# A change to a kernel

A Trainium2 kernel in raw Bass. Each change is traced through the code before it is run; then its result is given, and at the end why.

## The inputs

From the reference program:

~~~python
kernel_name = 'mk_adj_preln_d4_adj_r2_d4ff24'
~~~

The reference program's inputs, by name, type and shape:

~~~text
x: float32 [16, 512, 128]
adj: float32 [512, 512]
L0_gnn_Wp: float32 [128, 128]
L0_gnn_bp: float32 [128]
L0_gnn_a_src: float32 [128]
L0_gnn_a_dst: float32 [128]
L0_gnn_gat_g: float32 [128]
L0_gnn_gat_b: float32 [128]
L0_gnn_eps: float32 [1]
L0_gnn_W1: float32 [128, 128]
L0_gnn_b1: float32 [128]
L0_gnn_mlp_g: float32 [128]
L0_gnn_mlp_b: float32 [128]
L0_gnn_W2: float32 [128, 128]
L0_gnn_b2: float32 [128]
L1_gnn_W: float32 [2, 128, 128]
L1_gnn_e: float32 [1, 128]
L1_gnn_bias: float32 [128]
L2_gnn_weight: float32 [3, 1, 128, 128]
L2_gnn_bias: float32 [1, 1, 128]
L3_gnn_others_weight: float32 [128, 128]
L3_gnn_self_weight: float32 [128, 128]
L3_gnn_att_weight: float32 [256, 1]
~~~

## The kernel

This version passes the check below. Parts that the changes do not touch are left out, as marked.

~~~python
from contextlib import ExitStack
import concourse.bass as bass
from concourse import mybir
P = 128
ALU = mybir.AluOpType
ACT = mybir.ActivationFunctionType
F32 = mybir.dt.float32
F16 = mybir.dt.float16
AX_X = mybir.AxisListType.X
FLOAT_MIN = -3.4028234663852886e38
NEG_BIG = -9.0e15
LN_EPS = 1e-5
WS = 64.0
def build(nc, x, adj, Wp, bp, a_src, a_dst, gat_g, gat_b, eps, W1, b1, mlp_g, mlp_b, W2, b2,
          L1_W, L1_e, L1_bias, L2_weight, L2_bias, L3_others, L3_self, L3_att, out):
    B, N, D = x.shape
    T = N // P
    H = N // 2
    TH = T // 2
    assert D == P and N == 512 and L1_e.shape[1] == P
    WP, WZ, WO2, L1A, L1B, L2A, L2B, L2C, L3O, L3S = range(10)
    (R_BP, R_ASRC, R_ADST, R_GG, R_GB, R_B1, R_MG, R_MB, R_B2, R_L1, R_L2, R_A1, R_A2) = range(13)
    with ExitStack() as ctx:
        def sb(name, shape, dt=F32):
            return ctx.enter_context(nc.sbuf_tensor(name, shape, dt))
        def ps(name, shape=(P, 512), dt=F32):
            return ctx.enter_context(nc.psum_tensor(name, list(shape), dt))
# ... lines 28 to 31 left out
        pair_mask = sb("pair_mask", [P, T, H])
# ... lines 33 to 35 left out
        gin_t = sb("gin_t", [P, 2, T, N], F16)
# ... lines 37 to 44 left out
        mlp_col = sb("mlp_col", [P, 2])
        e_last = sb("e_last", [P, 1])
        eps1 = sb("eps1", [P, 1])
        ident = sb("ident", [P, P])
        ident16 = sb("ident16", [P, P], F16)
        ones = sb("ones", [P, P])
# ... lines 51 to 58 left out
        def area(at, per_part, inner):
            return work[:, at:at + per_part * inner].rearrange("p (a b) -> p a b", b=inner)
        wk1, wk2, wk3 = (area(k * T * N, T, N) for k in range(3))
        m_t, p_g, p_g2 = (area(k * T * P, T, P) for k in range(3))
        p_te, p_e = (area(3 * T * P + k * T * H, T, H) for k in range(2))
        rest = 3 * T * P + 2 * T * H
        p_lv = area(rest, 2, H)
        p_h, p_g2hl = (work[:, rest + k * T * P:rest + (k + 1) * T * P].bitcast(F16)
                       .rearrange("p (h t d) -> p h t d", h=2, t=T) for k in (1, 2))
        p_hT = work[:, rest + 3 * T * P:rest + 4 * T * P].bitcast(F16).rearrange("p (h n) -> p h n", h=2)
        assert rest + 4 * T * P <= 3 * T * N
        tri = sb("tri", [P, P])
        kcol = sb("kcol", [P, 1])
        krow = sb("krow", [P, P])
        small = sb("small", [P, 16, T])
        pick_t = sb("pick_t", [P, T, P], F16)
        q16 = sb("q16", [P, T, N], F16)
        norms = {"s": 1, "g": 2, "m": 2, "p": 1}
        stats = {k: sb(f"{k}_stats", [P, T, 6]) for k in norms}
        mv = {k: sb(f"{k}_mv", [P, T, 2]) for k in norms}
        rstd = {k: sb(f"{k}_rstd", [P, 4, T]) for k in norms}
        y = {k: sb(f"{k}_y", [P, T, P]) for k in norms}
        s_fT = sb("s_fT", [P, 2, N], F16)
        s_h1 = sb("s_h1", [P, T, P])
        s_s = sb("s_s", [P, 6, T])
        s_t = sb("s_t", [P, T, N])
        s_e = sb("s_e", [P, T, N])
        g_s = sb("g_s", [P, 2, T])
        g_pt = sb("g_pt", [P, T, N])
        g_y2 = sb("g_y2", [P, T, P])
        g_hg = sb("g_hg", [P, T, P])
        g_hghl = sb("g_hghl", [P, 2, T, P], F16)
        g_fT = sb("g_fT", [P, 2, N], F16)
        g_z = sb("g_z", [P, T, P])
        m_h = sb("m_h", [P, 2, T, P], F16)
        m_hT = sb("m_hT", [P, 2, N], F16)
# ... lines 95 to 98 left out
        bank = [ps(f"bank{i}") for i in range(8)]
        def halves(b):
            return b[:, :].bitcast(F16).rearrange("p (h n) -> p h n", h=2)
        pair_view = bank[7][:].rearrange("p (i c) -> p c i", c=2)
        names = """adj_loaded w_loaded rows_loaded x0_loaded x_loaded consts waits_passed
            pool_chain dve_chain adj_turned w_hi score_weights biases row_counts row_starts pick_ready picked
            edge_values spread edge_max edge_exp att_rows att_turned degrees degree_roots d_diag d_spread
            lap_rows lap_turned lap_cols lap_squared prepared
            s_turned s_hi s_lo s_rows s_src s_proj s_h1 s_max s_step s_negmax s_relu s_lrelu s_exp
            g_turned g_weighed g_recip g_recip2 g_heads g_v1 g_v2 g_gain g_shift g_hg g_hghi g_hglo
            g_sum g_hi g_lo g_z g_zturned g_zr g_zhi g_zlo g_out g_t x1_done
            m_hi m_lo m_off m_off_hi m_off_lo m_own m_own_hi m_own_lo m_mix x2_done
            m_lap m_lap_hi m_lap_lo m_cheb m_cheb_hi m_cheb_lo m_turned m_hT m_mix3 m_relu x3_done
            p_hi p_lo p_turned p_hT p_vec p_tenth p_lv p_vcol p_wtenth p_lw p_g p_max p_step p_negmax
            p_late p_exp p_recip p_gs p_g2 p_g2hi p_g2lo p_out x4_done out_stored""".split()
        for k in norms:
            names += [f"{k}_stats", f"{k}_mv", f"{k}_var", f"{k}_rstd", f"{k}_y"]
        S = {n: ctx.enter_context(nc.semaphore(n)) for n in names}
        block = ctx.enter_context(nc.Block())
        def flat(ap):
            return ap.rearrange("p t d -> p (t d)")
        def row4(r):
            return rows[:, r:r + 1, :].broadcast_to([P, T, P])
        def node_view(dram):
            return dram.rearrange("(t p) d -> p t d", p=P)
        def since(eng, sem, q, per, k):
            if isinstance(q, int) and per * q + k <= 0:
                return
            eng.wait_ge(sem, per * q + k)
        def since_apart(eng, sem, q, per, k):
            since(eng, sem, q, per, k)
            if not isinstance(q, int):
                eng.sem_inc(S["waits_passed"], 1)
        def normed(eng, stage, what, q, k):
            since(eng, S[f"{stage}_{what}"], q, norms[stage], k + 1)
        AHEAD = {n: k for k, names_ in (
            (3, "x_stats x_apply x_turn x_low score_rows score_src project scores negmax exp"),
            (2, "weigh weigh2 heads heads_stats heads_apply gat_out gat_low gin gin_low mlp_in mlp_stats mlp_apply "
                "mlp_turn mlp_low mlp_out"),
            (1, "l2_stats l2_apply l2_high l2_low off off_low own own_low l2_out l3_stats l3_apply l3_high l3_low "
                "lap lap_low cheb cheb_low l3_turn l3_out l3_add"),
            (0, "l4_stats l4_apply l4_high l4_low l4_turn pair_rows pair_lrelu pair_feats pair_cols pair_mask pair_max "
                "pair_exp pair_sums pair_scale late_high late_low l4_out")) for n in names_.split()}
        ORDER = {
            "pool": """l4_stats l2_stats x_stats heads_stats gat_out gat_low l3_stats scores mlp_stats late_high
                  mlp_low late_low l3_add""".split(),
            "act": """l4_high l2_high l4_turn off own x_turn pair_rows gat_out pair_cols project l3_high gin pair_exp
                  lap cheb scores late_high l3_turn exp l3_out mlp_turn""".split(),
            "dve": """l4_stats l2_stats weigh x_stats l4_apply l2_apply weigh2 x_apply l4_low l2_low heads_stats x_low
                  heads_apply off_low own_low pair_lrelu l2_out score_src l3_stats pair_mask l3_apply pair_max
                  l3_low gin_low lap_low cheb_low pair_sums pair_scale scores mlp_stats mlp_apply negmax l4_out
                  mlp_out""".split(),
            "pe": """weigh weigh2 heads l4_turn off own x_turn pair_rows pair_feats l2_out score_rows pair_cols
                  project gin lap cheb mlp_in l3_turn l3_out mlp_turn l4_out mlp_out""".split(),
        }
        LAST = 3
        def run(eng, order, step, prepare):
            for i in range(-LAST, 0):
                for k in range(4):
                    prepare(4 * (i + LAST) + k) if i < 2 - LAST and k < 1 else None
                for name in order:
                    if i + AHEAD[name] >= 0:
                        step(name, i + AHEAD[name])
                for k in range(1, 4):
                    prepare(4 * (i + LAST) + k) if i < 2 - LAST else None
            with eng.Fori(0, B - LAST) as i:
                for name in order:
                    step(name, i + AHEAD[name])
            for i in range(B - LAST, B):
                for name in order:
                    if i + AHEAD[name] < B:
                        step(name, i + AHEAD[name])
        @block.sync
        def _(sp):
# ... lines 173 to 185 left out
        def _(pool):
            def bcast(v):
                return v.rearrange("(o d) -> o d", o=1).broadcast_to([P, v.shape[0]])
# ... lines 189 to 193 left out
            pool.dma_start(e_col[:], L1_e.rearrange("o k -> k o")).then_inc(S["rows_loaded"], 16)
            pool.dma_start(mlp_col[:, 0:1], mlp_g.rearrange("(d o) -> d o", o=1)).then_inc(S["rows_loaded"], 16)
            pool.dma_start(mlp_col[:, 1:2], mlp_b.rearrange("(d o) -> d o", o=1)).then_inc(S["rows_loaded"], 16)
            pool.dma_start(e_last[:], L1_e[0:1, P - 1:P].broadcast_to([P, 1])).then_inc(S["rows_loaded"], 16)
            pool.dma_start(eps1[:], eps.rearrange("(o d) -> o d", o=1).broadcast_to([P, 1])).then_inc(
                S["rows_loaded"], 16)
            n = 0
            def link(ins):
                nonlocal n
                n += 1
                ins.then_inc(S["pool_chain"], 1)
                pool.wait_ge(S["pool_chain"], n)
# ... lines 206 to 214 left out
            pool.iota(krow[:], pattern=[[1, P]], base=0, channel_multiplier=0,
                      allow_small_or_imprecise_dtypes=True)
            pool.tensor_copy(ident16[:], ident[:]).then_inc(S["consts"], 1)
            def root(q, stage, k, eps_=LN_EPS):
                normed(pool, stage, "mv", q, k)
                if not isinstance(q, int):
                    pool.sem_inc(S["waits_passed"], 1)
                pool.tensor_scalar(rstd[stage][:, 0], mv[stage][:, :, 1], eps_, None, ALU.add).then_inc(
                    S[f"{stage}_var"], 1)
                normed(pool, stage, "var", q, k)
                pool.tensor_tensor(rstd[stage][:, 1], rstd[stage][:, 0], mhalf[:], ALU.pow).then_inc(
                    S[f"{stage}_rstd"], 1)
            def step(name, q):
                if name == "x_stats":
                    root(q, "s", 0)
                elif name == "scores":
                    for t in range(T):
                        since(pool, S["s_relu"], q, T, t + 1)
                        pool.tensor_tensor(s_e[:, t], s_e[:, t], s_t[:, t], ALU.add).then_inc(S["s_lrelu"], 1)
                elif name == "heads_stats":
                    since(pool, S["g_recip"], q, 1, 1)
                    pool.tensor_tensor(g_s[:, 1], g_s[:, 0], g_s[:, 0], ALU.mult).then_inc(S["g_recip2"], 1)
                    since(pool, S["g_recip2"], q, 1, 1)
                    normed(pool, "g", "mv", q, 0)
                    pool.tensor_tensor(rstd["g"][:, 2], mv["g"][:, :, 1], g_s[:, 1], ALU.mult).then_inc(S["g_v1"], 1)
                    since_apart(pool, S["g_v1"], q, 1, 1)
                    pool.tensor_scalar(rstd["g"][:, 0], rstd["g"][:, 2], LN_EPS, None, ALU.add).then_inc(
                        S["g_var"], 1)
                    normed(pool, "g", "var", q, 0)
                    pool.tensor_tensor(rstd["g"][:, 3], rstd["g"][:, 0], mhalf[:], ALU.pow).then_inc(S["g_v2"], 1)
                    since(pool, S["g_v2"], q, 1, 1)
                    pool.tensor_tensor(rstd["g"][:, 1], rstd["g"][:, 3], g_s[:, 0], ALU.mult).then_inc(
                        S["g_rstd"], 1)
                elif name == "gat_out":
                    normed(pool, "g", "y", q, 0)
                    pool.tensor_tensor(g_y2[:], y["g"][:], row4(R_GG), ALU.mult).then_inc(S["g_gain"], 1)
                    since(pool, S["g_gain"], q, 1, 1)
                    pool.tensor_tensor(g_y2[:], g_y2[:], row4(R_GB), ALU.add).then_inc(S["g_shift"], 1)
                elif name == "gat_low":
                    since(pool, S["g_hghi"], q, 1, 1)
                    pool.tensor_tensor(g_hghl[:, 1], g_hg[:], g_hghl[:, 0], ALU.subtract).then_inc(S["g_hglo"], 1)
                elif name == "mlp_stats":
                    root(q, "g", 1, LN_EPS * WS * WS)
                elif name == "mlp_low":
                    since(pool, S["g_zhi"], q, 1, 1)
                    pool.tensor_tensor(g_fT[:, 1], flat(g_z[:]), g_fT[:, 0], ALU.subtract).then_inc(S["g_zlo"], 1)
                elif name == "l2_stats":
                    root(q, "m", 0)
                elif name == "l3_stats":
                    root(q, "m", 1)
                elif name == "l3_add":
                    since_apart(pool, S["m_relu"], q, 1, 1)
                    pool.tensor_tensor(x_all[:, q], m_t, x_all[:, q], ALU.add).then_inc(S["x3_done"], 1)
                elif name == "l4_stats":
                    root(q, "p", 0)
                elif name == "late_high":
                    since(pool, S["p_gs"], q, 1, 1)
                    pool.tensor_tensor(p_g2, p_g, p_s[:, 5].unsqueeze(2).broadcast_to([P, T, P]),
                                       ALU.mult).then_inc(S["p_g2"], 1)
                elif name == "late_low":
                    since(pool, S["p_g2hi"], q, 1, 1)
                    pool.tensor_tensor(p_g2hl[:, 1], p_g2, p_g2hl[:, 0], ALU.subtract).then_inc(S["p_g2lo"], 1)
            run(pool, ORDER["pool"], step, lambda i: None)
        @block.scalar
        def _(act):
            act.wait_ge(S["w_loaded"], 160)
            act.activation(w_hl[:, 0], w_raw[:], ACT.Copy, scale=WS).then_inc(S["w_hi"], 1)
            def prepare(i):
                if i == 3:
                    act.wait_ge(S["edge_max"], 1)
                    for t in range(T):
                        ins = act.activation(wk1[:, t], wk2[:, t], ACT.Exp, bias=small[:, 6, t:t + 1],
                                             accum_out=small[:, 7, t:t + 1])
                    ins.then_inc(S["edge_exp"], 1)
                if i == 5:
                    act.wait_ge(S["degrees"], 1)
                    act.activation(small[:, 1], small[:, 0], ACT.Sqrt).then_inc(S["degree_roots"], 1)
            def step(name, q):
                if name == "x_turn":
                    since(act, S["s_turned"], q, 1, 1)
                    act.activation(s_fT[:, 0], bank[0][:], ACT.Relu).then_inc(S["s_hi"], 1)
                elif name == "project":
                    since(act, S["s_proj"], q, 1, 1)
                    since(act, S["g_heads"], q, 1, 0)
                    act.activation(flat(s_h1[:]), bank[0][:], ACT.Copy, scale=1.0 / WS).then_inc(S["s_h1"], 1)
                elif name == "scores":
                    since(act, S["g_turned"], q, T, 0)
                    since(act, S["g_recip"], q, 1, 0)
                    since(act, S["s_src"], q, 1, 1)
                    for t in range(T):
                        since(act, S["s_max"], q, T, t + 1)
                        act.activation(s_e[:, t], s_t[:, t], ACT.Relu, bias=s_s[:, 0, t:t + 1],
                                       scale=4.0).then_inc(S["s_relu"], 1)
                elif name == "exp":
                    since(act, S["s_negmax"], q, 1, 1)
                    for t in range(T):
                        since(act, S["s_lrelu"], q, T, t + 1)
                        act.activation(s_e[:, t], s_e[:, t], ACT.Exp, bias=s_s[:, 4, t:t + 1],
                                       accum_out=s_s[:, 5, t:t + 1]).then_inc(S["s_exp"], 1)
                elif name == "gat_out":
                    since(act, S["g_shift"], q, 1, 1)
                    act.activation(g_hg[:], g_y2[:], ACT.Relu).then_inc(S["g_hg"], 1)
                    act.activation(g_hghl[:, 0], g_y2[:], ACT.Relu).then_inc(S["g_hghi"], 1)
                elif name == "gin":
                    since(act, S["g_sum"], q, 1, 1)
                    act.activation(g_fT[:, 0], bank[3][:], ACT.Copy).then_inc(S["g_hi"], 1)
                elif name == "mlp_turn":
                    since(act, S["g_zturned"], q, 1, 1)
                    act.activation(flat(g_z[:]), bank[3][:], ACT.Relu, bias=mlp_col[:, 1:2],
                                   scale=mlp_col[:, 0:1]).then_inc(S["g_zr"], 1)
                    since(act, S["g_zr"], q, 1, 1)
                    act.activation(g_fT[:, 0], flat(g_z[:]), ACT.Copy).then_inc(S["g_zhi"], 1)
                elif name in ("l2_high", "l3_high"):
                    k = 0 if name == "l2_high" else 1
                    normed(act, "m", "y", q, k)
                    act.activation(m_h[:, 0], y["m"][:], ACT.Relu).then_inc(S["m_hi"], 1)
                elif name == "off":
                    since(act, S["m_off"], q, 1, 1)
                    act.activation(m_1[:, 0], bank[4][:], ACT.Copy).then_inc(S["m_off_hi"], 1)
                elif name == "own":
                    since(act, S["m_own"], q, 1, 1)
                    act.activation(m_2[:, 0], bank[5][:], ACT.Copy).then_inc(S["m_own_hi"], 1)
                elif name == "lap":
                    since(act, S["m_lap"], q, 1, 1)
                    act.activation(m_1[:, 0], bank[4][:], ACT.Copy).then_inc(S["m_lap_hi"], 1)
                elif name == "cheb":
                    since(act, S["m_cheb"], q, 1, 1)
                    act.activation(m_2[:, 0], bank[5][:], ACT.Copy).then_inc(S["m_cheb_hi"], 1)
                elif name == "l3_turn":
                    since(act, S["m_turned"], q, 1, 1)
                    act.activation(m_hT[:], halves(bank[4]), ACT.Copy).then_inc(S["m_hT"], 1)
                elif name == "l3_out":
                    since(act, S["m_mix3"], q, 1, 1)
                    act.activation(flat(m_t), bank[5][:], ACT.Relu, scale=1.0 / WS).then_inc(S["m_relu"], 1)
                elif name == "l4_high":
                    normed(act, "p", "y", q, 0)
                    act.activation(p_h[:, 0], y["p"][:], ACT.Relu).then_inc(S["p_hi"], 1)
                elif name == "l4_turn":
                    since(act, S["p_turned"], q, 1, 1)
                    act.activation(p_hT, halves(bank[6]), ACT.Copy).then_inc(S["p_hT"], 1)
                elif name == "pair_rows":
                    since(act, S["p_vec"], q, 1, 1)
                    act.activation(p_lv, pair_view, ACT.Copy, scale=0.1).then_inc(S["p_tenth"], 1)
                elif name == "pair_cols":
                    since(act, S["p_vcol"], q, 1, 1)
                    act.activation(p_lw[:], bank[7][:, 0:2], ACT.Copy, scale=0.1).then_inc(S["p_wtenth"], 1)
                elif name == "pair_exp":
                    since(act, S["p_negmax"], q, 1, 1)
# ... lines 363 to 367 left out
                elif name == "late_high":
                    since(act, S["p_g2"], q, 1, 1)
                    act.activation(p_g2hl[:, 0], p_g2, ACT.Copy).then_inc(S["p_g2hi"], 1)
            run(act, ORDER["act"], step, prepare)
        @block.vector
        def _(dve):
            n = 0
            def link(ins, named=None):
                nonlocal n
                if named:
                    ins.then_inc(S[named], 1)
                    dve.wait_ge(S[named], 1)
                else:
                    n += 1
                    ins.then_inc(S["dve_chain"], 1)
                    dve.wait_ge(S["dve_chain"], n)
# ... lines 384 to 410 left out
            for k, r in enumerate((R_BP, R_B1, R_B2, R_L1, R_L2)):
# ... lines 412 to 416 left out
                link(dve.scalar_tensor_tensor(out=b_hi, in0=b_hi, scalar=ident[:, 0:1], in1=b_lo, op0=ALU.mult,
                                              op1=ALU.add), "biases" if k == 4 else None)
            def split(o, src):
                link(dve.tensor_copy(o[:, 0], src))
                link(dve.tensor_tensor(o[:, 1], src, o[:, 0], ALU.subtract))
            def diag_block(m, t):
                return m[:, t, t * P:(t + 1) * P]
            def prepare(i):
# ... lines 425 to 509 left out
                if i == 7:
# ... lines 511 to 515 left out
                    link(dve.memset(small[:, 15], 0.0), "prepared")
            def measure(q, stage, k, src):
                for t in range(T):
                    ins = dve.bn_stats(stats[stage][:, t], src(t))
                ins.then_inc(S[f"{stage}_stats"], 1)
                since_apart(dve, S[f"{stage}_stats"], q, norms[stage], k + 1)
                for t in range(T):
                    ins = dve.bn_aggr(mv[stage][:, t], stats[stage][:, t])
                ins.then_inc(S[f"{stage}_mv"], 1)
            def apply(q, stage, k, src):
                normed(dve, stage, "rstd", q, k)
                for t in range(T):
                    ins = dve.tensor_scalar(y[stage][:, t], src(t), mv[stage][:, t, 0:1],
                                            rstd[stage][:, 1, t:t + 1], ALU.subtract, ALU.mult)
                ins.then_inc(S[f"{stage}_y"], 1)
            def low(out_, src, hi, floor=None):
                op = ALU.max if floor is not None else ALU.mult
                return dve.scalar_tensor_tensor(out=out_, in0=src, scalar=0.0 if floor is not None else 1.0,
                                                in1=hi, op0=op, op1=ALU.subtract)
            def step(name, q):
                if name == "x_stats":
                    dve.wait_ge(S["x0_loaded" if isinstance(q, int) and q == 0 else "x_loaded"], 16)
                    measure(q, "s", 0, lambda t: x_all[:, q, t])
                elif name == "x_apply":
                    apply(q, "s", 0, lambda t: x_all[:, q, t])
                elif name == "x_low":
                    since(dve, S["s_hi"], q, 1, 1)
                    low(s_fT[:, 1], bank[0][:], s_fT[:, 0], 0.0).then_inc(S["s_lo"], 1)
                elif name == "score_src":
                    since(dve, S["s_rows"], q, 1, 1)
                    dve.tensor_scalar(s_s[:, 0], bank[0][:, 0:T], score_w[:, 5:6], 0.8, ALU.add,
                                      ALU.mult).then_inc(S["s_src"], 1)
                elif name == "scores":
                    since_apart(dve, S["s_rows"], q, 1, 1)
                    for t in range(T):
                        dve.tensor_tensor_reduce(out=s_t[:, t], in0=bank[1][:], in1=gat_mask[:, t], scale=0.2,
                                                 scalar=FLOAT_MIN, op0=ALU.add, op1=ALU.max,
                                                 accum_out=s_s[:, 1, t:t + 1]).then_inc(S["s_max"], 1)
                elif name == "negmax":
                    since(dve, S["s_src"], q, 1, 1)
                    since(dve, S["s_max"], q, T, T)
                    dve.scalar_tensor_tensor(out=s_s[:, 2], in0=s_s[:, 1], scalar=4.0, in1=s_s[:, 0],
                                             op0=ALU.mult, op1=ALU.add).then_inc(S["s_step"], 1)
# ... lines 559 to 561 left out
                    since(dve, S["s_step"], q, 2, 2)
                    dve.tensor_scalar(s_s[:, 4], s_s[:, 3], -1.0, None, ALU.mult).then_inc(S["s_negmax"], 1)
                elif name in ("weigh", "weigh2"):
                    for t in (range(TH) if name == "weigh" else range(TH, T)):
                        since(dve, S["g_turned"], q, T, t + 1)
                        dve.tensor_tensor(g_pt[:, :, t * P:(t + 1) * P],
                                          bank[2 + t % 2][:].rearrange("p (j m) -> p j m", j=T),
                                          adj_t[:, :, t * P:(t + 1) * P], ALU.mult).then_inc(S["g_weighed"], 1)
                    if name == "weigh":
                        since(dve, S["s_exp"], q, T, T)
                        dve.reciprocal(g_s[:, 0], s_s[:, 5]).then_inc(S["g_recip"], 1)
                elif name == "heads_stats":
                    since(dve, S["g_heads"], q, 1, 1)
                    measure(q, "g", 0, lambda t: bank[2][:, t * P:(t + 1) * P])
                elif name == "heads_apply":
                    apply(q, "g", 0, lambda t: bank[2][:, t * P:(t + 1) * P])
                elif name == "gin_low":
                    since(dve, S["g_hi"], q, 1, 1)
                    low(g_fT[:, 1], bank[3][:], g_fT[:, 0]).then_inc(S["g_lo"], 1)
                elif name == "mlp_stats":
                    since(dve, S["g_z"], q, 1, 1)
                    measure(q, "g", 1, lambda t: bank[2][:, t * P:(t + 1) * P])
                elif name == "mlp_apply":
                    apply(q, "g", 1, lambda t: bank[2][:, t * P:(t + 1) * P])
                elif name == "mlp_out":
                    since(dve, S["g_out"], q, 1, 1)
                    dve.scalar_tensor_tensor(out=flat(g_z[:]), in0=bank[2][:], scalar=1.0 / WS, in1=flat(g_hg[:]),
                                             op0=ALU.mult, op1=ALU.add).then_inc(S["g_t"], 1)
                    since(dve, S["g_t"], q, 1, 1)
                    dve.scalar_tensor_tensor(out=x_all[:, q], in0=g_z[:], scalar=0.0, in1=x_all[:, q],
                                             op0=ALU.max, op1=ALU.add).then_inc(S["x1_done"], 1)
                elif name in ("l2_stats", "l3_stats"):
                    k = 0 if name == "l2_stats" else 1
                    since_apart(dve, S["x1_done" if k == 0 else "x2_done"], q, 1, 1)
                    measure(q, "m", k, lambda t: x_all[:, q, t])
                elif name in ("l2_apply", "l3_apply"):
                    apply(q, "m", 0 if name == "l2_apply" else 1, lambda t: x_all[:, q, t])
                elif name in ("l2_low", "l3_low"):
                    since(dve, S["m_hi"], q, 2, 1 if name == "l2_low" else 2)
                    low(flat(m_h[:, 1]), flat(y["m"][:]), flat(m_h[:, 0]), 0.0).then_inc(S["m_lo"], 1)
                elif name == "off_low":
                    since(dve, S["m_off_hi"], q, 1, 1)
                    low(m_1[:, 1], bank[4][:], m_1[:, 0]).then_inc(S["m_off_lo"], 1)
                elif name == "own_low":
                    since(dve, S["m_own_hi"], q, 1, 1)
                    low(m_2[:, 1], bank[5][:], m_2[:, 0]).then_inc(S["m_own_lo"], 1)
                elif name == "l2_out":
                    since(dve, S["m_mix"], q, 1, 1)
                    dve.scalar_tensor_tensor(out=x_all[:, q], in0=bank[4][:].rearrange("p (t d) -> p t d", t=T),
                                             scalar=1.0 / WS, in1=x_all[:, q], op0=ALU.mult,
                                             op1=ALU.add).then_inc(S["x2_done"], 1)
                elif name == "lap_low":
                    since(dve, S["m_lap_hi"], q, 1, 1)
                    low(m_1[:, 1], bank[4][:], m_1[:, 0]).then_inc(S["m_lap_lo"], 1)
                elif name == "cheb_low":
                    since(dve, S["m_cheb_hi"], q, 1, 1)
                    low(m_2[:, 1], bank[5][:], m_2[:, 0]).then_inc(S["m_cheb_lo"], 1)
                elif name == "l4_stats":
                    since_apart(dve, S["x3_done"], q, 1, 1)
# ... lines 621 to 623 left out
                elif name == "l4_low":
                    since(dve, S["p_hi"], q, 1, 1)
                    low(flat(p_h[:, 1]), flat(y["p"][:]), flat(p_h[:, 0]), 0.0).then_inc(S["p_lo"], 1)
                elif name == "pair_lrelu":
                    since(dve, S["p_tenth"], q, 1, 1)
# ... lines 629 to 670 left out
        def _(pe):
            def turn_all(banks, src, sem):
                for j in range(T):
                    for t in range(T):
                        ins = pe.transpose(banks[j][:, t * P:(t + 1) * P], src[:, t, j * P:(j + 1) * P], ident[:])
                    ins.then_inc(sem, 1)
            pe.wait_ge(S["consts"], 1)
            pe.wait_ge(S["adj_loaded"], 16)
# ... lines 679 to 715 left out
            def mm3(o, lh, ll, rh, rl, first, last):
                pe.matmul(o, lh, rh, start=first, stop=False)
                pe.matmul(o, lh, rl, start=False, stop=False)
                return pe.matmul(o, ll, rh, start=False, stop=last)
            def by_weight(b, parts, bias=None):
                if bias is not None:
                    pe.matmul(b[:], ones16[:], bias_hl[:, bias].rearrange("p t d -> p (t d)"), start=True,
                              stop=False)
                for t in range(T):
                    c = slice(t * P, (t + 1) * P)
                    for n, (f, w) in enumerate(parts):
                        last = n == len(parts) - 1 and (bias is None or t == T - 1)
                        ins = mm3(b[:, c], f[:, 0, c], f[:, 1, c], w_hl[:, 0, w], w_hl[:, 1, w],
                                  n == 0 and bias is None, last)
                return ins
            def over_nodes(b, h, m):
                for t in range(T):
                    ins = mm3(b[:], h[:, 0, t], h[:, 1, t], m[:, 0, t], m[:, 1, t], t == 0, t == T - 1)
                return ins
            def turn_parts(b, h):
                for part in range(2):
                    for t in range(T):
                        ins = pe.transpose(halves(b)[:, part, t * P:(t + 1) * P], h[:, part, t], ident16[:])
                return ins
            def step(name, q):
                if name == "x_turn":
                    normed(pe, "s", "y", q, 0)
                    since(pe, S["s_h1"], q, 1, 0)
                    for t in range(T):
                        ins = pe.transpose(bank[0][:, t * P:(t + 1) * P], y["s"][:, t], ident[:])
                    ins.then_inc(S["s_turned"], 1)
                elif name == "score_rows":
                    since(pe, S["s_lo"], q, 1, 1)
                    since(pe, S["s_max"], q, T, 0)
                    mm3(bank[1][:], dst_hl[:, 0], dst_hl[:, 1], s_fT[:, 0], s_fT[:, 1], True, True)
                    for t in range(T):
                        c = slice(t * P, (t + 1) * P)
                        ins = mm3(bank[0][:, t:t + 1], s_fT[:, 0, c], s_fT[:, 1, c], col_hl[:, 0, 0:1],
                                  col_hl[:, 1, 0:1], True, True)
                    ins.then_inc(S["s_rows"], 1)
                elif name == "project":
                    since(pe, S["s_src"], q, 1, 1)
                    by_weight(bank[0], [(s_fT, WP)], 0).then_inc(S["s_proj"], 1)
                elif name in ("weigh", "weigh2"):
                    for t in (range(TH) if name == "weigh" else range(TH, T)):
                        since(pe, S["s_exp"], q, T, t + 1)
                        if t < 2:
                            since(pe, S["x1_done" if t == 0 else "g_zr"], q, 1, 0)
                        else:
                            since(pe, S["g_weighed"], q, T, t - 1)
                        for j in range(T):
                            ins = pe.transpose(bank[2 + t % 2][:, j * P:(j + 1) * P], s_e[:, t, j * P:(j + 1) * P],
                                               ident[:])
                        ins.then_inc(S["g_turned"], 1)
                elif name == "heads":
                    since(pe, S["g_weighed"], q, T, T)
                    since(pe, S["s_h1"], q, 1, 1)
                    for t in range(T):
                        for j in range(T):
                            ins = pe.matmul(bank[2][:, t * P:(t + 1) * P], g_pt[:, j, t * P:(t + 1) * P], s_h1[:, j],
                                            start=(j == 0), stop=(j == T - 1))
                    ins.then_inc(S["g_heads"], 1)
                elif name == "gin":
                    since(pe, S["g_hglo"], q, 1, 1)
                    over_nodes(bank[3], g_hghl, gin_t).then_inc(S["g_sum"], 1)
                elif name == "mlp_in":
                    since(pe, S["g_lo"], q, 1, 1)
                    by_weight(bank[2], [(g_fT, WZ)], 1).then_inc(S["g_z"], 1)
                elif name == "mlp_turn":
                    normed(pe, "g", "y", q, 1)
                    for t in range(T):
                        ins = pe.transpose(bank[3][:, t * P:(t + 1) * P], y["g"][:, t], ident[:])
                    ins.then_inc(S["g_zturned"], 1)
                elif name == "mlp_out":
                    since(pe, S["g_zlo"], q, 1, 1)
                    by_weight(bank[2], [(g_fT, WO2)], 2).then_inc(S["g_out"], 1)
                elif name == "off":
                    since(pe, S["m_lo"], q, 2, 1)
                    over_nodes(bank[4], m_h, att_t).then_inc(S["m_off"], 1)
                elif name == "own":
                    since(pe, S["m_lo"], q, 2, 1)
                    since(pe, S["m_relu"], q, 1, 0)
                    for t in range(T):
                        ins = mm3(bank[5][:, t * P:(t + 1) * P], m_h[:, 0, t], m_h[:, 1, t], att_d[:, 0, t],
                                  att_d[:, 1, t], True, True)
                    ins.then_inc(S["m_own"], 1)
                elif name == "l2_out":
                    since(pe, S["m_off_lo"], q, 1, 1)
                    since(pe, S["m_own_lo"], q, 1, 1)
                    by_weight(bank[4], [(m_2, L1A), (m_1, L1B)], 3).then_inc(S["m_mix"], 1)
                elif name == "lap":
                    since(pe, S["m_lo"], q, 2, 2)
                    over_nodes(bank[4], m_h, lap_t).then_inc(S["m_lap"], 1)
                elif name == "cheb":
                    since(pe, S["m_lo"], q, 2, 2)
                    over_nodes(bank[5], m_h, cheb_t).then_inc(S["m_cheb"], 1)
                elif name == "l3_turn":
                    since(pe, S["m_lap_lo"], q, 1, 1)
                    turn_parts(bank[4], m_h).then_inc(S["m_turned"], 1)
                elif name == "l3_out":
                    since(pe, S["m_hT"], q, 1, 1)
                    since(pe, S["m_cheb_lo"], q, 1, 1)
                    by_weight(bank[5], [(m_hT, L2A), (m_1, L2B), (m_2, L2C)], 4).then_inc(S["m_mix3"], 1)
                elif name == "l4_turn":
                    since(pe, S["p_lo"], q, 1, 1)
# ... lines 821 to 825 left out
                elif name == "pair_feats":
                    since(pe, S["p_hT"], q, 1, 1)
                    by_weight(bank[6], [(p_hT, L3O)]).then_inc(S["p_g"], 1)
                elif name == "pair_cols":
                    since(pe, S["p_lv"], q, 1, 1)
# ... lines 831 to 858 left out
_INS = ['x', 'adj', 'L0_gnn_Wp', 'L0_gnn_bp', 'L0_gnn_a_src', 'L0_gnn_a_dst', 'L0_gnn_gat_g', 'L0_gnn_gat_b',
# ... lines 860 to 862 left out
def kernel(**inputs):
# ... lines 864 to 869 left out
    for name in _INS:
        a = _np.ascontiguousarray(inputs[name])
        arrays[f"in_{name}_dram"] = a
        args.append(nc.dram_tensor(f"in_{name}_dram", a.shape, _mybir.dt.from_np(a.dtype), kind="ExternalInput").ap())
    shape = inputs["x"].shape
    args.append(nc.dram_tensor("out_dram", shape, _mybir.dt.float32, kind="ExternalOutput").ap())
# ... lines 876 to 879 left out
~~~

## The check

Each version is built for the chip and then run in the instruction-level simulator with its race detector on. The run must end, and the outputs must be finite and agree with the reference within bounds. A version can fail by a data race, a semaphore race, a deadlock, NaN or inf, wrong values, a read of memory that it has not written, or a refusal by the build. The simulator fills memory that was never written with NaN and refuses most reads of bytes that still belong to an earlier tile.

## Change 1, to the kernel above

~~~diff
--- before.py
+++ after.py
@@ -73,7 +73,7 @@
         small = sb("small", [P, 16, T])
         pick_t = sb("pick_t", [P, T, P], F16)
         q16 = sb("q16", [P, T, N], F16)
-        norms = {"s": 1, "g": 2, "m": 2, "p": 1}
+        norms = {"s": 1, "g": 1, "f": 1, "m": 2, "p": 1}
         stats = {k: sb(f"{k}_stats", [P, T, 6]) for k in norms}
         mv = {k: sb(f"{k}_mv", [P, T, 2]) for k in norms}
         rstd = {k: sb(f"{k}_rstd", [P, 4, T]) for k in norms}
@@ -132,26 +132,27 @@
         def normed(eng, stage, what, q, k):
             since(eng, S[f"{stage}_{what}"], q, norms[stage], k + 1)
         AHEAD = {n: k for k, names_ in (
-            (3, "x_stats x_apply x_turn x_low score_rows score_src project scores negmax exp"),
-            (2, "weigh weigh2 heads heads_stats heads_apply gat_out gat_low gin gin_low mlp_in mlp_stats mlp_apply "
-                "mlp_turn mlp_low mlp_out"),
+            (4, "x_stats x_apply x_turn x_low score_rows score_src project scores negmax exp"),
+            (3, "weigh weigh2 heads heads_stats heads_apply"),
+            (2, "gat_out gat_low gin gin_low mlp_in mlp_stats mlp_apply mlp_turn mlp_low mlp_out"),
             (1, "l2_stats l2_apply l2_high l2_low off off_low own own_low l2_out l3_stats l3_apply l3_high l3_low "
                 "lap lap_low cheb cheb_low l3_turn l3_out l3_add"),
             (0, "l4_stats l4_apply l4_high l4_low l4_turn pair_rows pair_lrelu pair_feats pair_cols pair_mask pair_max "
                 "pair_exp pair_sums pair_scale late_high late_low l4_out")) for n in names_.split()}
         ORDER = {
-            "pool": """l4_stats l2_stats x_stats heads_stats gat_out gat_low l3_stats scores mlp_stats late_high
+            "pool": """x_stats l4_stats l2_stats heads_stats scores gat_out gat_low l3_stats mlp_stats late_high
                   mlp_low late_low l3_add""".split(),
-            "act": """l4_high l2_high l4_turn off own x_turn pair_rows gat_out pair_cols project l3_high gin pair_exp
-                  lap cheb scores late_high l3_turn exp l3_out mlp_turn""".split(),
-            "dve": """l4_stats l2_stats weigh x_stats l4_apply l2_apply weigh2 x_apply l4_low l2_low heads_stats x_low
-                  heads_apply off_low own_low pair_lrelu l2_out score_src l3_stats pair_mask l3_apply pair_max
-                  l3_low gin_low lap_low cheb_low pair_sums pair_scale scores mlp_stats mlp_apply negmax l4_out
+            "act": """x_turn l4_high l2_high project scores l4_turn off own pair_rows gat_out gin pair_cols l3_high
+                  pair_exp lap cheb late_high l3_turn exp l3_out mlp_turn""".split(),
+            "dve": """x_stats l4_stats l2_stats weigh x_apply l4_apply l2_apply weigh2 x_low score_src l4_low l2_low
+                  heads_stats scores heads_apply off_low own_low pair_lrelu l2_out gin_low l3_stats pair_mask
+                  l3_apply pair_max mlp_stats mlp_apply l3_low lap_low cheb_low pair_sums pair_scale negmax l4_out
                   mlp_out""".split(),
-            "pe": """weigh weigh2 heads l4_turn off own x_turn pair_rows pair_feats l2_out score_rows pair_cols
-                  project gin lap cheb mlp_in l3_turn l3_out mlp_turn l4_out mlp_out""".split(),
+            "pe": """weigh weigh2 x_turn score_rows heads project l4_turn off own pair_rows pair_feats l2_out gin
+                  pair_cols mlp_in lap cheb l3_turn l3_out mlp_turn l4_out mlp_out""".split(),
         }
-        LAST = 3
+        LAST = 4
+        GAP = AHEAD["x_turn"] - AHEAD["gin"]
         def run(eng, order, step, prepare):
             for i in range(-LAST, 0):
                 for k in range(4):
@@ -254,7 +255,7 @@
                     since(pool, S["g_hghi"], q, 1, 1)
                     pool.tensor_tensor(g_hghl[:, 1], g_hg[:], g_hghl[:, 0], ALU.subtract).then_inc(S["g_hglo"], 1)
                 elif name == "mlp_stats":
-                    root(q, "g", 1, LN_EPS * WS * WS)
+                    root(q, "f", 0, LN_EPS * WS * WS)
                 elif name == "mlp_low":
                     since(pool, S["g_zhi"], q, 1, 1)
                     pool.tensor_tensor(g_fT[:, 1], flat(g_z[:]), g_fT[:, 0], ALU.subtract).then_inc(S["g_zlo"], 1)
@@ -313,14 +314,16 @@
                                        accum_out=s_s[:, 5, t:t + 1]).then_inc(S["s_exp"], 1)
                 elif name == "gat_out":
                     since(act, S["g_shift"], q, 1, 1)
+                    since(act, S["g_t"], q, 1, 0)
+                    since(act, S["g_sum"], q, 1, 0)
                     act.activation(g_hg[:], g_y2[:], ACT.Relu).then_inc(S["g_hg"], 1)
                     act.activation(g_hghl[:, 0], g_y2[:], ACT.Relu).then_inc(S["g_hghi"], 1)
                 elif name == "gin":
                     since(act, S["g_sum"], q, 1, 1)
-                    act.activation(g_fT[:, 0], bank[3][:], ACT.Copy).then_inc(S["g_hi"], 1)
+                    act.activation(g_fT[:, 0], bank[1][:], ACT.Copy).then_inc(S["g_hi"], 1)
                 elif name == "mlp_turn":
                     since(act, S["g_zturned"], q, 1, 1)
-                    act.activation(flat(g_z[:]), bank[3][:], ACT.Relu, bias=mlp_col[:, 1:2],
+                    act.activation(flat(g_z[:]), bank[1][:], ACT.Relu, bias=mlp_col[:, 1:2],
                                    scale=mlp_col[:, 0:1]).then_inc(S["g_zr"], 1)
                     since(act, S["g_zr"], q, 1, 1)
                     act.activation(g_fT[:, 0], flat(g_z[:]), ACT.Copy).then_inc(S["g_zhi"], 1)
@@ -574,18 +577,19 @@
                     since(dve, S["g_heads"], q, 1, 1)
                     measure(q, "g", 0, lambda t: bank[2][:, t * P:(t + 1) * P])
                 elif name == "heads_apply":
+                    since(dve, S["g_gain"], q, 1, 0)
                     apply(q, "g", 0, lambda t: bank[2][:, t * P:(t + 1) * P])
                 elif name == "gin_low":
                     since(dve, S["g_hi"], q, 1, 1)
-                    low(g_fT[:, 1], bank[3][:], g_fT[:, 0]).then_inc(S["g_lo"], 1)
+                    low(g_fT[:, 1], bank[1][:], g_fT[:, 0]).then_inc(S["g_lo"], 1)
                 elif name == "mlp_stats":
                     since(dve, S["g_z"], q, 1, 1)
-                    measure(q, "g", 1, lambda t: bank[2][:, t * P:(t + 1) * P])
+                    measure(q, "f", 0, lambda t: bank[0][:, t * P:(t + 1) * P])
                 elif name == "mlp_apply":
-                    apply(q, "g", 1, lambda t: bank[2][:, t * P:(t + 1) * P])
+                    apply(q, "f", 0, lambda t: bank[0][:, t * P:(t + 1) * P])
                 elif name == "mlp_out":
                     since(dve, S["g_out"], q, 1, 1)
-                    dve.scalar_tensor_tensor(out=flat(g_z[:]), in0=bank[2][:], scalar=1.0 / WS, in1=flat(g_hg[:]),
+                    dve.scalar_tensor_tensor(out=flat(g_z[:]), in0=bank[0][:], scalar=1.0 / WS, in1=flat(g_hg[:]),
                                              op0=ALU.mult, op1=ALU.add).then_inc(S["g_t"], 1)
                     since(dve, S["g_t"], q, 1, 1)
                     dve.scalar_tensor_tensor(out=x_all[:, q], in0=g_z[:], scalar=0.0, in1=x_all[:, q],
@@ -737,16 +741,19 @@
                     for t in range(T):
                         ins = pe.transpose(halves(b)[:, part, t * P:(t + 1) * P], h[:, part, t], ident16[:])
                 return ins
+            def passed_scores(sem, q, per):
+                if not isinstance(q, int) or q + GAP < B:
+                    since(pe, sem, q + GAP, per, per)
             def step(name, q):
                 if name == "x_turn":
                     normed(pe, "s", "y", q, 0)
-                    since(pe, S["s_h1"], q, 1, 0)
+                    since(pe, S["x1_done"], q - GAP, 1, 0)
                     for t in range(T):
                         ins = pe.transpose(bank[0][:, t * P:(t + 1) * P], y["s"][:, t], ident[:])
                     ins.then_inc(S["s_turned"], 1)
                 elif name == "score_rows":
                     since(pe, S["s_lo"], q, 1, 1)
-                    since(pe, S["s_max"], q, T, 0)
+                    since(pe, S["g_zr"], q - GAP, 1, 0)
                     mm3(bank[1][:], dst_hl[:, 0], dst_hl[:, 1], s_fT[:, 0], s_fT[:, 1], True, True)
                     for t in range(T):
                         c = slice(t * P, (t + 1) * P)
@@ -759,8 +766,10 @@
                 elif name in ("weigh", "weigh2"):
                     for t in (range(TH) if name == "weigh" else range(TH, T)):
                         since(pe, S["s_exp"], q, T, t + 1)
-                        if t < 2:
-                            since(pe, S["x1_done" if t == 0 else "g_zr"], q, 1, 0)
+                        if t == 0:
+                            normed(pe, "g", "y", q - 1, 0)
+                        elif t == 1:
+                            since(pe, S["g_weighed"], q, T, 0)
                         else:
                             since(pe, S["g_weighed"], q, T, t - 1)
                         for j in range(T):
@@ -777,18 +786,20 @@
                     ins.then_inc(S["g_heads"], 1)
                 elif name == "gin":
                     since(pe, S["g_hglo"], q, 1, 1)
-                    over_nodes(bank[3], g_hghl, gin_t).then_inc(S["g_sum"], 1)
+                    passed_scores(S["s_max"], q, T)
+                    over_nodes(bank[1], g_hghl, gin_t).then_inc(S["g_sum"], 1)
                 elif name == "mlp_in":
                     since(pe, S["g_lo"], q, 1, 1)
-                    by_weight(bank[2], [(g_fT, WZ)], 1).then_inc(S["g_z"], 1)
+                    passed_scores(S["s_h1"], q, 1)
+                    by_weight(bank[0], [(g_fT, WZ)], 1).then_inc(S["g_z"], 1)
                 elif name == "mlp_turn":
-                    normed(pe, "g", "y", q, 1)
-                    for t in range(T):
-                        ins = pe.transpose(bank[3][:, t * P:(t + 1) * P], y["g"][:, t], ident[:])
+                    normed(pe, "f", "y", q, 0)
+                    for t in range(T):
+                        ins = pe.transpose(bank[1][:, t * P:(t + 1) * P], y["f"][:, t], ident[:])
                     ins.then_inc(S["g_zturned"], 1)
                 elif name == "mlp_out":
                     since(pe, S["g_zlo"], q, 1, 1)
-                    by_weight(bank[2], [(g_fT, WO2)], 2).then_inc(S["g_out"], 1)
+                    by_weight(bank[0], [(g_fT, WO2)], 2).then_inc(S["g_out"], 1)
                 elif name == "off":
                     since(pe, S["m_lo"], q, 2, 1)
                     over_nodes(bank[4], m_h, att_t).then_inc(S["m_off"], 1)
~~~

### Trace

1. The diff, in order.
- `norms`: "g" drops to 1, "f": 1 is new. New tensors and five new semaphores `f_*`.
- `AHEAD`: scores 4, weigh to heads_apply 3, gat_out to mlp_out 2. `LAST = 4`, `GAP = 2`, all four ORDER lists move.
- pool mlp_stats: `root(q, "f", 0, ...)`.
- act gat_out: waits on g_t and g_sum. act gin and mlp_turn read bank 1.
- dve heads_apply: wait on g_gain. gin_low reads bank 1; mlp_stats, mlp_apply and mlp_out read bank 0, through "f".
- pe: `passed_scores`; x_turn waits x1_done, score_rows waits g_zr, weigh t=0 and t=1 have new waits; gin and mlp_turn write bank 1, mlp_in and mlp_out bank 0.

2. Shapes and space. T=4. "f" adds 96 + 32 + 64 + 2048 = 2240 bytes per partition. The total depends on B and left-out allocations, so it cannot be formed. Semaphores: 113 listed plus 25 is 138, under the 256 on the core, of which some are reserved. Each f tensor has a writer before its reader: bn_stats, bn_aggr, pool root, mlp_apply.

3. `run`. Trips -4 and -3 do prepare(0..7), the same first two trips as before. The first gin moves from the second trip to the third, so it reads gin_t later. Weigh(0) stays in the second trip. The dve and pe preparation lines are left out and are not judged.

4. Bank 0 on entry. Does dropping `since(pe, S["s_h1"], q, 1, 0)` expose act project's read? x_turn(1) waits x1_done >= -1, which returns at once. But pe has just run weigh2(0), waiting s_exp >= 4. The act exp that raises it follows project(0) in ACT's list, and the Trainium skill's PSUM page gives ScalarE a strict FIFO queue. Its exp also waited s_lrelu, fed by act's own later scores. x_turn(2) follows weigh2(1), s_exp >= 8, likewise. x_turn(3) waits x1_done >= 1, the end of mlp_out(0). Closed for the first trips.

5. Bank 0, middle trip i=0. x_turn(4) waits x1_done >= 2: mlp_out(1) ran in trip -1. score_rows waits s_lo, project waits s_src >= 5, act raises s_h1 to 5. mlp_in(2) calls `passed_scores(S["s_h1"], q, 1)`, which is s_h1 >= 5. dve mlp_stats and mlp_apply then read; pe mlp_out waits g_zlo, which descends from f_y. The next x_turn(5) waits x1_done >= 3, exactly mlp_out(2).

6. Bank 0, drain. In trip B-4, mlp_in(B-2) skips `passed_scores`, and no x_turn is there to wait x1_done. Does it overwrite dve mlp_out(B-3)'s operand? mlp_in waits g_lo >= B-1; dve issues that gin_low after mlp_out(B-3) on its FIFO, and mlp_out's second instruction waited g_t, incremented by the one that reads bank 0. That wait closes it. project(B-1) was covered at mlp_in(B-3).

7. Bank 1. score_rows(4) waits g_zr >= 2, act's read in mlp_turn(1). For q=1, 2 that wait vanishes, but s_lo(q) comes from dve after scores(q-1), whose s_max was waited by negmax(q-1). gin(2) waits s_max >= 4*4+4 = 20, all four reads of scores(4). mlp_turn(2) writes after f_y; act's and dve's gin reads are behind g_lo, waited at mlp_in. In the drain gin(B-2) waits g_hglo, whose g_hghi comes from act after mlp_turn(B-3), whose own second activation waited g_zr. No gap.

8. Banks 2 and 3. Weigh(q) t=0 waits g_y >= q: heads_apply(q-1), the last reader of bank 2. For q=0 the value is 0 and returns. t=1 waits g_weighed >= 4q, covering bank 3's t=3 read of q-1. t=2 waits 4q+1, t=3 waits 4q+2. heads waits 4q+4. No MLP access to these banks remains.

9. y["g"] now crosses trips. At i=0 dve heads_apply(3) overwrites what pool gat_out(2) reads. `since(dve, S["g_gain"], q, 1, 0)` gives g_gain >= 3, raised by gat_out(2). Held. y["f"]: mlp_apply(q) comes after dve mlp_out(q-1), which waited g_out, behind pe's mlp_turn(q-1).

10. g_hg and g_hghl. act gat_out(q) waits g_t >= q (mlp_out(q-1) read g_hg) and g_sum >= q (gin(q-1) read g_hghl). Pool's earlier read of part 0 precedes g_shift(q), since it waits g_hghi. g_y2 is rewritten only after gat_low waited g_hghi. Part 1 is written after g_hghi(q), hence after g_sum >= q.

11. Other skewed data. rstd["g"] is written after g_mv(q), behind dve heads_apply(q-1). g_s[:, 0] at weigh(q) follows heads_apply(q-1), which waited g_rstd, pool's last use. s_h1: act project(4) waits g_heads >= 4, and pe lists heads(3) before project(4). s_e: act scores(4) waits g_turned >= 16. s_t at dve scores(4) follows weigh's s_exp >= 16. g_fT[:, 0] at act gin(q) follows g_sum(q), behind pe mlp_out(q-1).

12. Can the new order lock? Trip i. pe weighs; dve weighs; x_turn, act x_turn, x_low, score_rows, score_src, project, act project in turn. dve heads_stats and scores need only heads and s_rows. The risky edge: heads_apply(i+3) needs pool gat_out(i+2), which stands behind pool scores(i+4), which needs act scores(i+4), which needs dve scores. dve lists scores before heads_apply, and act's project and scores precede l4_turn. So it advances.

13. Second half. act gat_out follows pair_rows; gat_low; pe gin after l2_out, whose off_low and own_low precede gin_low on dve. act gin precedes pair_cols; pe pair_cols precedes mlp_in, with p_lv from pair_lrelu earlier. mlp_stats waits g_z; pool mlp_stats follows l3_stats, whose dve half is earlier. exp follows negmax. pool mlp_low needs act mlp_turn, pe mlp_turn precedes l4_out, and late_low then feeds l4_out. No cycle in printed lines; pair-stage waits are partly left out.

14. Semaphore sources: each f_ semaphore and each newly waited one rises from one engine, in order, and is never cleared in print. Dynamic `q - GAP`, `q - 1` and `q + GAP` stay positive in Fori. Arithmetic on f is the old arithmetic: eps LN_EPS*WS*WS, bank contents still scaled by WS.

15. Weighing. No fault is found. The riskiest new access is heads_apply overwriting y["g"] one node set ahead of gat_out, closed by the g_gain wait; next are the drain-trip writes of banks 0 and 1, closed by g_lo and g_hglo. What remains is unseen preparation code and the unsummed SBUF space. The forecast is a pass.

Verdict before the run: it passes the check (chance of passing: 85 in 100).

### Result

The version passed the check.

## Why change 1 passed

A near version failed with a data race:

~~~text
RaceCondition: Single-core race (core 0)
WRITE(g_hghl) without proper synchronization with prior op READ(g_hghl) which is PE instruction #249, but this WRITE is only synchronized with PE instructions through #247.
Prior Instruction I-2372 :  PE Matmult out=[dt.float32@bank1_set:[[512, 128], [1, 512]]] in=[dt.float16@gin_t_set+2048:[[4096, 128], [1, 512]], dt.float16@g_hghl_set:[[1024, 128], [1, 128]]] start_tensor_calc=False stop_tensor_calc=False tile_size=(128, 128) tile_position=(0, 0) 
[cut]
~~~

From that version to this one:

~~~diff
--- before.py
+++ after.py
@@ -134,6 +134,6 @@
         AHEAD = {n: k for k, names_ in (
             (4, "x_stats x_apply x_turn x_low score_rows score_src project scores negmax exp"),
-            (3, "weigh weigh2 heads heads_stats heads_apply gat_out gat_low"),
-            (2, "gin gin_low mlp_in mlp_stats mlp_apply mlp_turn mlp_low mlp_out"),
+            (3, "weigh weigh2 heads heads_stats heads_apply"),
+            (2, "gat_out gat_low gin gin_low mlp_in mlp_stats mlp_apply mlp_turn mlp_low mlp_out"),
             (1, "l2_stats l2_apply l2_high l2_low off off_low own own_low l2_out l3_stats l3_apply l3_high l3_low "
                 "lap lap_low cheb cheb_low l3_turn l3_out l3_add"),
@@ -315,4 +315,6 @@
                 elif name == "gat_out":
                     since(act, S["g_shift"], q, 1, 1)
+                    since(act, S["g_t"], q, 1, 0)
+                    since(act, S["g_sum"], q, 1, 0)
                     act.activation(g_hg[:], g_y2[:], ACT.Relu).then_inc(S["g_hg"], 1)
                     act.activation(g_hghl[:, 0], g_y2[:], ACT.Relu).then_inc(S["g_hghi"], 1)
@@ -576,4 +578,5 @@
                     measure(q, "g", 0, lambda t: bank[2][:, t * P:(t + 1) * P])
                 elif name == "heads_apply":
+                    since(dve, S["g_gain"], q, 1, 0)
                     apply(q, "g", 0, lambda t: bank[2][:, t * P:(t + 1) * P])
                 elif name == "gin_low":
~~~

The weakest place is the overwrite of `g_hghl` and `g_hg` for the next `q`. In the near version `gat_out` had stage 3 and `gin` stage 2. In one trip ACT therefore ran `gat_out` for q before its own `gin` for q-1, whose `since(act, S["g_sum"], q, 1, 1)` would have shown that PE was done. Nothing earlier covered PE's read. The message says so: the WRITE of `g_hghl` is ordered only through PE #247, while PE #249, a matmul into bank 1 reading `g_hghl` with `gin_t`, still reads it.

Here `gat_out` has stage 2, so `gin` for q-1 belongs to the previous trip. `since(act, S["g_sum"], q, 1, 0)` waits for g_sum >= q, which is all of `gin` for q-1. `since(act, S["g_t"], q, 1, 0)` does the same for DVE's read of `g_hg`. At stage 3 that g_t wait would need `mlp_out` for q-1, which needs ACT's `gin`, listed later in the same trip: a cycle (not run).

The move puts `heads_apply` one q ahead of `gat_out`, so `since(dve, S["g_gain"], q, 1, 0)` must protect `y["g"]`. The deciding rule, a write needs proper synchronization with another engine's earlier reads of the same bytes, comes from the message; the counts come from the code.

On a chip. No chip run of this version is shown, and a pass in the simulator leaves that open.

The trace in hindsight. The forecast was right. Step 10 decided it: "g_sum >= q (gin(q-1) read g_hghl)" recounts correctly and answers the near version's race. Its reason for Pool's read of part 0, "since it waits g_hghi", is thin; a chain that closes it is g_hglo to PE's `gin` to g_sum. Step 9's count also holds: for q=3, g_gain >= 3 comes from `gat_out` for q=2. The bank counts 20, 4q+1 and 4q+2, and 2240 bytes and 138 semaphores, recount the same. Steps 3, 13 and 15 left the preparation code, pair-stage waits and SBUF total open; the pass settles these for the check only.

To carry over. When a stage of a software pipeline moves to another trip offset, for each single buffer it writes, check that the writer waits for the previous item's readers on other engines, and that this wait does not depend on an instruction listed later in the same trip on the writer's own queue.
